# A change to a kernel

A Trainium2 kernel in raw Bass. Each change is traced through the code before it is run; then its result is given, and at the end why.

## The inputs

From the reference program:

~~~python
kernel_name = 'mk_decoder_preln_d4_seqx_r8_a9a95b'
~~~

The reference program's inputs, by name, type and shape:

~~~text
x: float32 [8, 256, 128]
ctx_1024: float32 [8, 256, 128]
fside_BxSxS2_0: float32 [8, 256, 256]
mask_BxSxS2_ik1: int32 [8, 256, 256]
mask_Bx1xSxS2_ik1: int32 [8, 1, 256, 256]
L0_attn_Wq: float32 [128, 128]
L0_attn_bq: float32 [128]
L0_attn_Wk: float32 [128, 128]
L0_attn_bk: float32 [128]
L0_attn_Wv: float32 [128, 128]
L0_attn_bv: float32 [128]
L0_attn_Wo: float32 [128, 128]
L0_attn_bo: float32 [128]
L0_attn_token_positions: int32 [256]
L0_xattn_wq_k: float32 [128, 128]
L0_xattn_wq_b: float32 [128]
L0_xattn_wk_k: float32 [128, 128]
L0_xattn_wk_b: float32 [128]
L0_xattn_wv_k: float32 [128, 128]
L0_xattn_wv_b: float32 [128]
L0_xattn_wo_k: float32 [128, 128]
L0_xattn_wo_b: float32 [128]
L0_ffn_centroids: float32 [8, 128]
L0_ffn_w1: float32 [8, 128, 512]
L0_ffn_b1: float32 [8, 512]
L0_ffn_w2: float32 [8, 512, 128]
L0_ffn_b2: float32 [8, 128]
L0_ffn_gamma: float32 [8, 128]
L0_ffn_beta: float32 [8, 128]
L1_attn_W_q: float32 [128, 128]
L1_attn_W_k: float32 [128, 128]
L1_attn_W_v: float32 [128, 128]
L1_attn_W_o: float32 [128, 128]
L1_xattn_WQ: float32 [128, 128]
L1_xattn_bQ: float32 [128]
L1_xattn_WK: float32 [128, 128]
L1_xattn_bK: float32 [128]
L1_xattn_WV: float32 [128, 128]
L1_xattn_bV: float32 [128]
L1_xattn_WO: float32 [128, 128]
L1_xattn_bO: float32 [128]
L1_ffn_w_gate: float32 [128, 8]
L1_ffn_b_gate: float32 [8]
L1_ffn_W1: float32 [8, 128, 512]
L1_ffn_b1: float32 [8, 512]
L1_ffn_W2: float32 [8, 512, 128]
L1_ffn_b2: float32 [8, 128]
L2_attn_norm_weight: float32 [128]
L2_attn_w_qkv: float32 [384, 128]
L2_attn_temperature: float32 [8, 1, 1]
L2_attn_w_out: float32 [128, 128]
L2_xattn_Wq: float32 [128, 128]
L2_xattn_Wk: float32 [128, 128]
L2_xattn_Wv: float32 [128, 128]
L2_ffn_Wr: float32 [8, 128]
L2_ffn_br: float32 [8]
L2_ffn_W1: float32 [8, 512, 128]
L2_ffn_b1: float32 [8, 512]
L2_ffn_W2: float32 [8, 128, 512]
L2_ffn_b2: float32 [8, 128]
L3_attn_W_in: float32 [642, 128]
L3_attn_conv_w: float32 [384, 1, 4]
L3_attn_conv_b: float32 [384]
L3_attn_A_log: float32 [2]
L3_attn_dt_bias: float32 [2]
L3_attn_D_skip: float32 [2]
L3_attn_W_out: float32 [128, 256]
L3_xattn_Wq: float32 [128, 128]
L3_xattn_bq: float32 [128]
L3_xattn_Wk: float32 [128, 128]
L3_xattn_bk: float32 [128]
L3_xattn_Wv: float32 [128, 128]
L3_xattn_bv: float32 [128]
L3_xattn_Wo: float32 [128, 128]
L3_xattn_bo: float32 [128]
L3_ffn_gate: float32 [8, 128]
L3_ffn_corr_bias: float32 [8]
L3_ffn_w1: float32 [8, 64, 64]
L3_ffn_w2: float32 [8, 64, 64]
L3_ffn_fc1_w: float32 [64, 128]
L3_ffn_fc2_w: float32 [128, 64]
L3_ffn_up_w: float32 [512, 128]
L3_ffn_down_w: float32 [128, 512]
~~~

## The kernel

This version passes the check below. Parts that the changes do not touch are left out, as marked.

~~~python
from contextlib import ExitStack
import concourse.bass as bass
import numpy as np
from concourse import mybir
F32 = mybir.dt.float32
BF16 = mybir.dt.bfloat16
I32 = mybir.dt.int32
ALU = mybir.AluOpType
ACT = mybir.ActivationFunctionType
ENGINE = mybir.EngineType
AX = mybir.AxisListType.X
P = 128
B, S, D = 8, 256, 128
# ... lines 14 to 16 left out
T = NT // P
# ... lines 18 to 20 left out
HP = H // 2
DEPTH = 3
E, F = 8, 512
FC = F // P
BLOCKS = 23
CAP = 2048
SORTED_ROWS = E * CAP + 1024
TAPS = 4
EPS = 1e-5
BIG = 2.0 ** 100
LOWEST = -3.0e38
SLOTS_OF_STACK = 8
NMAX = 3
ATTN = ("L0a", "L0x", "L1a", "L1x", "L3x")
STAGES = ("L0a", "L0x", "L0f", "L1a", "L1x", "L1f", "L2a", "L2x", "L2f", "L3a", "L3x", "L3f")
COMMON = [("ident", P), ("neg_q", P), ("neg_k", P), ("rope_cos", S), ("rope_sin", S), ("tri", P), ("ones", P),
          ("countdown", E), ("numbers", BLOCKS), ("pick_heads", 72), ("token_id", B * TS), ("trash", BLOCKS), ("row_of", 1), ("region", E)]
WEIGHTS = {st: [(f"{st}_{n}", k) for n, k in (
    ("wq", P), ("wqs", P), ("wk", P), ("wks", P), ("wv", P), ("wo", P),
    ("bq", 1), ("bqs", 1), ("bk", 1), ("bks", 1), ("bv", 2 * P), ("bo", P))] for st in ATTN}
WEIGHTS["L0f"] = [("L0_gate", E), ("L0_b1", E * FC), ("L0_b2", E * P), ("L0_gamma", E), ("L0_beta", E)]
WEIGHTS["L1f"] = [("L1_gate", E), ("L1_gate_bias", E), ("L1_b1", E * FC), ("L1_b2", E * P)]
WEIGHTS["L2f"] = [("L2_gate", E), ("L2_gate_bias", E), ("L2_b1", E * FC), ("L2_b2", E * P)]
WEIGHTS["L2a"] = [("L2a_qkv", 3 * P), ("L2a_out", P), ("L2a_norm", 1), ("L2a_temp", 1), ("block_diag", P)]
WEIGHTS["L2x"] = [("L2x_q", P), ("L2x_qs", P), ("L2x_k", P), ("L2x_ks", P), ("L2x_v", P),
                  ("xq_cos", S), ("xq_sin", S), ("xk_cos", S), ("xk_sin", S), ("decay0", S)]
WEIGHTS["L3a"] = [("L3a_z", 2 * P), ("L3a_xs", 2 * P), ("L3a_b", 64), ("L3a_c", 64), ("L3a_dt", 2),
                  ("L3a_taps_xs", TAPS * 2 * P), ("L3a_taps_b", TAPS * 64), ("L3a_taps_c", TAPS * 64),
                  ("L3a_bias_xs", 2), ("L3a_bias_b", 1), ("L3a_bias_c", 1), ("L3a_alog", 2), ("L3a_dtb", 2),
                  ("L3a_skip", 2), ("L3a_out", 2 * P)]
WEIGHTS["L3f"] = [("L3f_gate", E), ("L3f_corr", E), ("L3f_fc1", P), ("L3f_w1", E * 64), ("L3f_w2", 4 * P),
                  ("L3f_fc2", P), ("L3f_up", 4 * P), ("L3f_down", 4 * P), ("pick_pairs", 4 * P)]
def ranges(pairs):
    out, at = {}, 0
    for name, n in pairs:
        out[name] = (at, at + n)
        at += n
    return out
COLS = {}
for _pairs in (COMMON, *WEIGHTS.values()):
    COLS.update(ranges(_pairs))
HOME = {name: k for k, st in enumerate(STAGES) for name, _ in WEIGHTS[st]}
width = lambda pairs: sum(n for _, n in pairs)
STAGE_COLS = max(width(pairs) for pairs in WEIGHTS.values())
KEEP = """x_in w_in stage_w ffn_w0 ffn_w1 ffn_w2 ctx_tok ctx_psum ctx_done rows_zero setup image_set out_done
go_pe go_act go_dve go_pool scattered""".split()
KEEP += [f"y_out{k}" for k in range(4)]
ALL_STAGES = "iter_done dve_step act_step pool_step ln_mv ln_r0 xn_ready xT_psum xT_ready y_psum".split()
PASS_SEMS = {
    "attention": """k_psum q_psum v_psum v_ready k_hi q_hi k_read q_read k_parts q_parts k_image0 k_image1 q_image0 q_image1
        k_stack0_0 k_stack0_1 k_stack1_0 k_stack1_1 k_stack2_0 k_stack2_1
        q_stack0_0 q_stack0_1 q_stack1_0 q_stack1_1 q_stack2_0 q_stack2_1 max_in0 max_in1 mask_in neg_ready gate_in0 gate_in1 gate_in2
# ... lines 73 to 79 stand in the diff
    "retention": "q_psum k_psum v_psum v_ready a_in a_out b_in".split(),
    "state_space": """v_ready tr_psum gexp_in gexp_out z_psum h_raw h_ready a_in a_out b_in b_out c_in c_out
        d_in d_out e_out f_in f_out""".split(),
    "latent_experts": """gate_psum gate_mask maskT_psum maskT_ready gexp_in gexp_out z_psum h_raw g_psum h_ready
        h_used yT_ready a_in a_out b_in b_out c_in""".split(),
}
SEMS = list(dict.fromkeys(KEEP + ALL_STAGES + sum(PASS_SEMS.values(), [])))
class Step:
    def __init__(self, eng, sem):
        self.eng, self.sem, self.n = eng, sem, 0
    def mark(self, ins):
        self.n += 1
        return ins.then_inc(self.sem, 1)
    def __call__(self, ins):
        self.mark(ins)
        self.eng.wait_ge(self.sem, self.n)
class Core:
    def __init__(self, nc, ctx, dram):
        self.nc, self.dram = nc, dram
        self.sem = {n: ctx.enter_context(nc.semaphore(n)) for n in SEMS}
        sb = lambda name, shape, dt=F32: ctx.enter_context(nc.sbuf_tensor(name, shape, dt))
        self.X = sb("X", [P, B * TS, D])
        self.ctxT = sb("ctxT", [P, B * S])
        self.W = sb("W", [P, width(COMMON)])
        self.stage_W = [sb(f"stage_W{k}", [P, STAGE_COLS]) for k in range(2)]
        self.at = 0
        self.ffn = [sb(f"ffn_w{n}_", [P, E * F]) for n in (1, 2)]
        self.ident_b = sb("ident_b", [P, P], BF16)
        self.causal_q = sb("causal_q", [P, S], BF16)
        self.neg_k = sb("neg_k", [P, P], BF16)
        self.tri_b = sb("tri_b", [P, P], BF16)
        self.ones_b = sb("ones_b", [P, P], BF16)
        self.zeros = sb("zeros", [P, 2 * (D + 1)])
        self.n_experts = 0
        self.n_setup = 3
        self.PS = ctx.enter_context(nc.psum_tensor("PS", [P, 8, 512], F32))
    def buffers(self, stack):
        st = STAGES[self.at]
        return lambda name, shape, dt=F32: stack.enter_context(self.nc.sbuf_tensor(f"{st}_{name}", shape, dt))
    def w(self, name, rows=P):
        a, b = COLS[name]
        src = self.W if name in dict(COMMON) else self.stage_W[HOME[name] % 2]
        return src[0:rows, a:b]
def load_next_weights(core, sp):
    if core.at + 1 < len(STAGES):
        st = STAGES[core.at + 1]
        sp.dma_start(core.stage_W[(core.at + 1) % 2][:, 0:width(WEIGHTS[st])], core.dram[f"small_{st}"])\
            .then_inc(core.sem["stage_w"], 16)
def await_next_weights(core, sp):
    if core.at + 1 < len(STAGES):
        sp.wait_ge(core.sem["stage_w"], 16 * (core.at + 2))
def end_pass(core, eng, go):
# ... lines 132 to 140 left out
def ln_buffers(core, c, tiles=T, turned=True):
# ... lines 142 to 146 left out
def tokens_of(core, it):
    return core.X[:, bass.ds(it * T, T), :]
def dve_norm_stats(core, dve, step, L, src, n, tiles, slot=0, rms=False, eps=EPS):
# ... lines 150 to 161 left out
def dve_norm_apply(core, dve, step, L, src, dst, ready, n, tiles, slot=0, rms=False):
# ... lines 163 to 174 left out
def dve_layernorm(core, dve, step, L, src, dst, ready, n=0, rms=False, eps=EPS, tiles=T):
    dve_norm_stats(core, dve, step, L, src, n, tiles, n, rms, eps)
    dve_norm_apply(core, dve, step, L, src, dst, ready, n, tiles, n, rms)
def act_layernorm(core, act, step, L, n=0, slot=None):
# ... lines 179 to 193 left out
def dve_residual(core, dve, it, add, wait, base=None):
# ... lines 195 to 197 left out
def attention(core, sts):
    nc, s, PS, w = core.nc, core.sem, core.PS, core.w
# ... lines 200 to 238 left out
    with ExitStack() as c:
# ... lines 240 to 271 left out
        core.n_setup = set_up
# ... lines 273 to 287 left out
        with nc.Block() as block:
# ... lines 289 to 445 left out
            def _(pe):
# ... lines 447 to 503 left out
                def times_wo(i, bank, n):
# ... lines 505 to 510 left out
                    ins.then_inc(s["y_psum"], 1)
# ... lines 512 to 616 left out
            def _(act):
# ... lines 618 to 635 left out
                for n in SLOTS:
# ... lines 637 to 670 left out
                    if i is not None:
                        act.wait_ge(s["aT_psum"], i + 1)
                        if i > 0:
                            act.wait_ge(s["y_psum"], i)
# ... lines 675 to 684 left out
            def _(dve):
# ... lines 686 to 747 left out
                for n in SLOTS:
# ... lines 749 to 781 left out
                    i = at(n, K + 1)
                    if i is not None and items[i][0] in ROPE:
                        rotate(i, "k", f_bank(K))
                    i = at(n, K + 2)
                    if i is not None and items[i][0] not in ROPE:
                        take_rest(i, "k", f_bank(K))
                    i = at(n, Q + 1)
                    if i is not None and items[i][0] in ROPE:
                        rotate(i, "q", f_bank(Q))
                    i = at(n, Q + 2)
                    if i is not None and items[i][0] not in ROPE:
                        take_rest(i, "q", f_bank(Q))
                    i = at(n, K_CUT)
                    if i is not None and i < EARLY:
                        cut(dve, v, step, i, items[i][0], "k")
                    i = at(n, Q_CUT)
                    if i is not None and i < EARLY:
                        cut(dve, v, step, i, items[i][0], "q")
                    i = at(n, V + 1)
                    if i is not None:
                        take_v(i, f_bank(V))
                    i = at(n, SEL + 1)
                    if i is not None:
                        dve.wait_ge(s["heads_psum"], i + 1)
                        v.reciprocal(rden[:, :].unsqueeze(2), heads()[:, :, DH:DH + 1]).then_inc(s["den_done"], 1)
                    i = at(n, SEL + 2)
                    if i is not None:
                        dve.wait_ge(s["den_done"], i + 1)
                        if i > 0:
                            dve.wait_ge(s["aT_psum"], i)
                        v.tensor_tensor(A[:, :, :].rearrange("p t (h d) -> p (t h) d", h=H), heads()[:, :, 0:DH],
                                        rden[:, :].unsqueeze(2).broadcast_to([P, TS * H, DH]), ALU.mult)\
                            .then_inc(s["a_ready"], 1)
                    i = at(n, Y + 1)
                    if i is not None:
                        st, b = items[i]
                        x = core.X[:, b * TS:(b + 1) * TS, :]
                        dve.wait_ge(s["y_psum"], i + 1)
                        if st != "L1a":
                            dve.wait_ge(s["xb_ready"], i - xb_from + 1)
                        v.tensor_tensor(x, PS[:, f_bank(Y), 0:S].rearrange("p (t d) -> p t d", t=TS),
                                        Xb[:, :, :] if st != "L1a" else x, ALU.add).then_inc(s["x_done"], 1)
                end_pass(core, dve, "go_dve")
def experts(core, st):
    nc, s, PS, w = core.nc, core.sem, core.PS, core.w
    ly = st[:2]
    core.n_experts += 1
    nth = core.n_experts
    W1, W2 = core.ffn
    two_norms = st == "L0f"
    TT = ALL_TILES
    QT = 4
# ... lines 834 to 840 stand in the diff
        norms = 2 if two_norms else 1
        st6, mv = sb("st6", [P, norms, TT, 6]), sb("mv", [P, norms, TT, 2])
        var, lnv, r0, nsq, rstd = (sb(n, [P, norms, TT]) for n in ("var", "lnv", "r0", "nsq", "rstd"))
        row = sb("row", [P, TT, D + 1])
        xn = sb("xn", [P, TT, D]) if two_norms else row
        xT = sb("xT", [P, TT * P])
        lg, eq, sc, cum = (sb(n, [P, TT, E]) for n in ("lg", "eq", "sc", "cum"))
        msk = sb("msk", [P, TT, E], BF16)
        mx, mc, gain = (sb(n, [P, TT]) for n in ("mx", "mc", "gain"))
        here, sofar = sb("here", [P, NQ, E]), sb("sofar", [P, NQ, E], BF16)
        posf, pos = sb("posf", [P, TT]), sb("pos", [P, TT], I32)
        tot, nb, jump = sb("tot", [P, E]), sb("nb", [P, E]), sb("jump", [P, E - 1])
        over = sb("over", [P, E, TT])
        ends = [sb(f"ends{k}", [P, E // 2 + E]) for k in range(2)]
        past, pick = sb("past", [P, BLOCKS, E]), sb("pick", [P, BLOCKS, E - 1])
        ebf, local, left, rowf = (sb(n, [P, BLOCKS]) for n in ("ebf", "local", "left", "rowf"))
        valid, home = sb("valid", [P, BLOCKS]), sb("home", [P, BLOCKS])
        out_row = sb("out_row", [P, BLOCKS], I32)
        STEPS = {"one": 1, "chunks": FC, "channels": D, "hidden": F}
        eb = {n: sb(f"eb_{n}", [P, BLOCKS], I32) for n in STEPS}
        first_row = sb("first_row", [P, BLOCKS], I32)
        xs = sb("xs", [P, XS_RING, D + 1])
        xsT = sb("xsT", [P, 2, P])
        w1 = sb("w1", [P, 2, F])
        hT = sb("hT", [P, 2, FC, P])
        ys = sb("ys", [P, YS_RING, D])
        yg = sb("yg", [P, TT, D])
        group = lambda g: slice(g * QT, (g + 1) * QT)
        blocks_out = lambda k, n: 16 * ((nth - 1) * len(range(k, BLOCKS, YS_RING)) + n)
        if two_norms:
            NORMED = ((0, 0), (0, 1), (1, 0), (1, 1), (0, 2), (1, 2), (0, 3), (1, 3))
            ROOTS_FIRST = ((0, 1, 2), (3, 4), (5, 6), (7,))
        else:
            NORMED = ((0, 0), (0, 1), (0, 2), (0, 3))
            ROOTS_FIRST = ((0, 1), (2,), (3,), ())
        def registers(tile, a, b, engine, top):
            return nc.values_load_multi_w_load_instructions(tile[0:1, a:b], engines=(engine,), min_val=0, max_val=top)[1]
        with nc.Block() as block:
            @block.sync
            def _(sp):
                load_next_weights(core, sp)
                sp.wait_ge(s["scattered"], 16 * TT * nth)
                sp.wait_ge(s["plan_ready"], len(STEPS) + 1)
                for a, b in HALVES:
                    rows = registers(first_row, a, b, ENGINE.SP, (E - 1) * CAP + (BLOCKS - 1) * P)
                    for j in range(a, b):
                        if j >= XS_RING:
                            sp.wait_ge(s["out_row"], j - XS_RING + 1)
                        sp.dma_start(xs[:, j % XS_RING, :], core.dram["sorted_in"][bass.ds(rows[j - a], P), :])\
                            .then_inc(s[f"xs_in{j % XS_RING}"], 16)
                for k in range(YS_RING):
                    sp.wait_ge(s[f"y_out{k}"], blocks_out(k, len(range(k, BLOCKS, YS_RING))))
# ... lines 893 to 898 left out
            def _(pool):
# ... lines 900 to 903 left out
                for g in range(NQ):
                    pool.wait_ge(s["pos_ready"], g + 1)
                    pool.wait_ge(s["row_ready"], g + 1)
                    for t in range(g * QT, (g + 1) * QT):
                        pool.indirect_dma_start(core.dram["sorted_in"], bass.IndirectOffsetOnAxis(pos[:, t:t + 1], 0),
                                                row[:, t, :], None).then_inc(s["scattered"], 16)
                for j in range(BLOCKS):
                    pool.wait_ge(s["out_row"], j + 1)
                    pool.wait_ge(s["y_ready"], j + 1)
                    pool.indirect_dma_start(core.dram["by_token"], bass.IndirectOffsetOnAxis(out_row[:, j:j + 1], 0),
                                            ys[:, j % YS_RING, :], None).then_inc(s[f"y_out{j % YS_RING}"], 16)
                end_pass(core, pool, "go_pool")
            @block.tensor
            def _(pe):
                mm, tr = nc.tensor.matmul, nc.tensor.transpose
                free = dict(skip_group_check=True)
                def turn_group(g):
                    pe.wait_ge(s["xn_ready" if two_norms else "row_ready"], g + 1)
                    for t in range(QT):
                        ins = tr(PS[:, XT_BANK + g, t * P:(t + 1) * P], xn[:, g * QT + t, 0:D], w("ident"))
                    ins.then_inc(s["xT_psum"], 1)
                def gate_group(g):
                    pe.wait_ge(s["xT_ready"], g + 1)
                    if g >= 2:
                        pe.wait_ge(s["lg_ready"], g - 1)
                    for t in range(QT):
                        ins = mm(PS[:, GATE_BANK + g % 2, t * E:(t + 1) * E], xT[:, (g * QT + t) * P:(g * QT + t + 1) * P],
                                 w(f"{ly}_gate"), start=(t == 0), stop=True, **free)
                    ins.then_inc(s["gate_psum"], 1)
                def count_group(g):
                    pe.wait_ge(s["gate_mask"], g + 1)
                    if g >= 2:
                        pe.wait_ge(s["cum_used"], g - 1)
                    o = PS[:, CUM_BANK + g % 2, 0:QT * E].rearrange("p (t e) -> p t e", t=QT)
                    ins = mm(o, core.tri_b[:, :], msk[:, group(g), :], start=True, stop=True, **free)
                    for t in range(QT - 1):
                        later = QT - 1 - t
                        ins = mm(o[:, t + 1:QT, :], core.ones_b[:, :],
                                 msk[:, g * QT + t, :].unsqueeze(1).broadcast_to([P, later, E]), start=False, stop=True, **free)
                    if g > 0:
                        ins = mm(o, core.ones_b[:, :], sofar[:, g - 1, :].unsqueeze(1).broadcast_to([P, QT, E]),
                                 start=False, stop=True, **free)
                    ins.then_inc(s["cum_psum"], 1)
                for g in range(NQ + 1):
                    if g < NQ:
                        turn_group(g)
                    if g >= 1:
                        gate_group(g - 1)
                        count_group(g - 1)
                pe.wait_ge(s["sofar_ready"], NQ)
                mm(PS[:, GATE_BANK, 0:E], core.ones_b[:, :], sofar[:, NQ - 1, :], start=True, stop=True, **free)\
                    .then_inc(s["tot_psum"], 1)
                pe.wait_ge(s["plan_ready"], len(STEPS) + 1)
                pe.wait_ge(s[f"ffn_w{ly[1]}"], 32)
                regs = []
                def turn(j):
                    pe.wait_ge(s[f"xs_in{j % XS_RING}"], 16 * (j // XS_RING + 1))
                    if j >= 2:
                        pe.wait_ge(s["xsT_ready"], j - 1)
                    tr(PS[:, X_BANK + j % 2, 0:P], xs[:, j % XS_RING, 0:D], w("ident")).then_inc(s["xsT_psum"], 1)
                def first(j):
# ... lines 965 to 977 stand in the diff
                        ins = mm(PS[:, Y_BANK + j % 2, 0:P], hT[:, j % 2, ch, :],
                                 W2[:, bass.ds(regs[j] + ch * P, P)], start=(ch == 0), stop=(ch == FC - 1), **free)
                    ins.then_inc(s["y_psum"], 1)
                for j in range(BLOCKS + 2):
                    if j < BLOCKS:
                        turn(j)
                    if 1 <= j <= BLOCKS:
                        first(j - 1)
                    if j >= 2:
                        for a, b in HALVES:
                            if j - 2 == a:
                                regs += list(registers(eb["hidden"], a, b, ENGINE.PE, (E - 1) * F))
                        second(j - 2)
                end_pass(core, pe, "go_pe")
            @block.scalar
            def _(act):
                a = nc.scalar.activation
                step = Step(act, s["act_step"])
                def root(n, k, g):
                    act.wait_ge(s["ln_mv"], n + 1)
                    step(a(lnv[:, k, group(g)], var[:, k, group(g)], ACT.Ln))
                    a(r0[:, k, group(g)], lnv[:, k, group(g)], ACT.Exp, scale=-0.5).then_inc(s["ln_r0"], 1)
                for g in range(NQ):
                    for n in ROOTS_FIRST[g]:
                        root(n, *NORMED[n])
                    act_copy(core, act, xT[:, g * QT * P:(g + 1) * QT * P], PS[:, XT_BANK + g, :], s["xT_psum"], g + 1, s["xT_ready"])
                act.wait_ge(s["plan_ready"], len(STEPS) + 1)
                if st == "L1f":
                    act.wait_ge(s["gexp_in"], 1)
                    a(sc[:, :, :], eq[:, :, :], ACT.Exp).then_inc(s["gexp_out"], 1)
                if st == "L0f":
                    act.wait_ge(s["gexp_in"], 1)
                    a(gain[:, :], mx[:, :], ACT.Exp, scale=-1.0).then_inc(s["gexp_out"], 1)
                for lo, hi in HALVES:
                    chunk = registers(eb["chunks"], lo, hi, ENGINE.Activation, (E - 1) * FC)
                    for j in range(lo, hi):
# ... lines 1014 to 1020 stand in the diff
            @block.vector
            def _(dve):
                v = nc.vector
                bc = lambda ap, n=TT: ap.unsqueeze(2).broadcast_to([P, n, E])
                bt = lambda ap, n=TT: ap.unsqueeze(1).broadcast_to([P, n, E])
                step = Step(dve, s["dve_step"])
                tile = lambda t: core.X[:, t, :]
                def stats(k, g):
                    src = tile if k == 0 else lambda t: xn[:, t, 0:D]
                    for t in range(g * QT, (g + 1) * QT):
                        step.mark(v.bn_stats(st6[:, k, t, :], src(t)))
                    dve.wait_ge(s["dve_step"], step.n)
                    for t in range(g * QT, (g + 1) * QT):
                        step.mark(v.bn_aggr(mv[:, k, t, :], st6[:, k, t, :]))
                    dve.wait_ge(s["dve_step"], step.n)
                    v.tensor_scalar(var[:, k, group(g)], mv[:, k, group(g), 1], EPS, None, ALU.add).then_inc(s["ln_mv"], 1)
                def apply(k, g, ready):
                    dve.wait_ge(s["ln_r0"], NORMED.index((k, g)) + 1)
                    q = group(g)
                    step(v.tensor_tensor(nsq[:, k, q], r0[:, k, q], r0[:, k, q], ALU.mult))
                    step(v.tensor_tensor(nsq[:, k, q], nsq[:, k, q], var[:, k, q], ALU.mult))
                    step(v.tensor_scalar(nsq[:, k, q], nsq[:, k, q], -0.5, 1.5, ALU.mult, ALU.add))
                    step(v.tensor_tensor(rstd[:, k, q], r0[:, k, q], nsq[:, k, q], ALU.mult))
                    for t in range(g * QT, (g + 1) * QT):
                        src, dst = (tile(t), xn) if k == 0 else (xn[:, t, 0:D], row)
                        ins = v.tensor_scalar(dst[:, t, 0:D], src, mv[:, k, t, 0:1], rstd[:, k, t:t + 1], ALU.subtract, ALU.mult)
                    ins.then_inc(s[ready], 1)
                    if k == 0 and two_norms:
                        dve.wait_ge(s[ready], g + 1)
                def route(g):
                    q = group(g)
                    dve.wait_ge(s["gate_psum"], g + 1)
                    logits = PS[:, GATE_BANK + g % 2, 0:QT * E].rearrange("p (t e) -> p t e", t=QT)
                    if ly == "L0":
                        v.tensor_copy(lg[:, q, :], logits).then_inc(s["lg_ready"], 1)
                    else:
                        v.tensor_tensor(lg[:, q, :], logits, bt(w(f"{ly}_gate_bias"), QT), ALU.add).then_inc(s["lg_ready"], 1)
                    dve.wait_ge(s["lg_ready"], g + 1)
                    step(v.tensor_reduce(mx[:, q], lg[:, q, :], AX, ALU.max))
                    step(v.tensor_tensor(eq[:, q, :], lg[:, q, :], bc(mx[:, q], QT), ALU.is_equal))
                    step(v.tensor_tensor(sc[:, q, :], eq[:, q, :], bt(w("countdown"), QT), ALU.mult))
                    step(v.tensor_reduce(mc[:, q], sc[:, q, :], AX, ALU.max))
                    v.tensor_tensor(msk[:, q, :], sc[:, q, :], bc(mc[:, q], QT), ALU.is_equal).then_inc(s["gate_mask"], 1)
                    dve.wait_ge(s["gate_mask"], g + 1)
                    step(v.tensor_reduce(here[:, g, :], msk[:, q, :].rearrange("p t e -> p e t"), AX, ALU.add))
                    if g == 0:
                        v.tensor_copy(sofar[:, g, :], here[:, g, :]).then_inc(s["sofar_ready"], 1)
                    else:
                        v.tensor_tensor(sofar[:, g, :], here[:, g, :], sofar[:, g - 1, :], ALU.add).then_inc(s["sofar_ready"], 1)
                    dve.wait_ge(s["sofar_ready"], g + 1)
                def place(g):
                    q = group(g)
# ... lines 1073 to 1079 left out
                v.tensor_copy(row[:, :, D:D + 1], w("token_id").unsqueeze(2)).then_inc(s["id_ready"], 1)
                dve.wait_ge(s["id_ready"], 1)
# ... lines 1082 to 1084 left out
                    if two_norms:
                        apply(0, g, "xn_ready")
                        stats(1, g)
                    else:
                        apply(0, g, "row_ready")
                    if g > 0:
                        route(g - 1)
                    if g > 0 and g + 1 < NQ:
                        stats(0, g + 1)
                    if two_norms:
                        apply(1, g, "row_ready")
                    if g > 0:
                        place(g - 1)
                route(NQ - 1)
                place(NQ - 1)
                dve.wait_ge(s["pads"], 2)
                dve.wait_ge(s["tot_psum"], 1)
                step(v.tensor_copy(tot[:, :], PS[:, GATE_BANK, 0:E]))
                step(v.tensor_scalar(nb[:, :], tot[:, :], 1.0 / P, None, ALU.mult))
                step(v.tensor_tensor(over[:, :, :], nb[:, :].unsqueeze(2).broadcast_to([P, E, TT]),
                                     w("numbers")[:, 0:TT].unsqueeze(1).broadcast_to([P, E, TT]), ALU.is_gt))
                step(v.tensor_reduce(ends[0][:, E // 2:], over[:, :, :], AX, ALU.add))
                step(v.tensor_copy(nb[:, :], ends[0][:, E // 2:]))
                m = 0
                for shift in (1, 2, 4):
                    step(v.tensor_tensor(ends[1 - m][:, E // 2:], ends[m][:, E // 2:],
                                         ends[m][:, E // 2 - shift:E // 2 + E - shift], ALU.add))
                    m = 1 - m
                step(v.tensor_tensor(past[:, :, :], ends[m][:, E // 2:].unsqueeze(1).broadcast_to([P, BLOCKS, E]),
                                     w("numbers")[:, 0:BLOCKS].unsqueeze(2).broadcast_to([P, BLOCKS, E]), ALU.is_le))
                step(v.tensor_reduce(ebf[:, :], past[:, :, :], AX, ALU.add))
                step(v.tensor_scalar(ebf[:, :], ebf[:, :], float(E - 1), None, ALU.min))
                step(v.tensor_tensor(pick[:, :, :], past[:, :, 0:E - 1],
                                     nb[:, 0:E - 1].unsqueeze(1).broadcast_to([P, BLOCKS, E - 1]), ALU.mult))
                step(v.tensor_reduce(local[:, :], pick[:, :, :], AX, ALU.add))
                step(v.tensor_tensor(local[:, :], w("numbers")[:, 0:BLOCKS], local[:, :], ALU.subtract))
                step(v.tensor_scalar(rowf[:, :], ebf[:, :], float(CAP), None, ALU.mult))
                v.scalar_tensor_tensor(first_row[:, :], local[:, :], float(P), rowf[:, :], ALU.mult, ALU.add)\
                    .then_inc(s["plan_ready"], 1)
                for n, k in STEPS.items():
                    v.tensor_scalar(eb[n][:, :], ebf[:, :], float(k), None, ALU.mult).then_inc(s["plan_ready"], 1)
                step(v.tensor_tensor(jump[:, :], tot[:, 1:E], tot[:, 0:E - 1], ALU.subtract))
                step(v.tensor_tensor(pick[:, :, :], past[:, :, 0:E - 1],
                                     jump[:, :].unsqueeze(1).broadcast_to([P, BLOCKS, E - 1]), ALU.mult))
                step(v.tensor_reduce(left[:, :], pick[:, :, :], AX, ALU.add))
                step(v.scalar_tensor_tensor(left[:, :], local[:, :], -float(P), left[:, :], ALU.mult, ALU.add))
                step(v.tensor_scalar(left[:, :], left[:, :], tot[:, 0:1], w("row_of"), ALU.add, ALU.subtract))
                step(v.tensor_scalar(valid[:, :], left[:, :], 0.0, None, ALU.is_gt))
                if st == "L0f":
                    step(v.tensor_scalar(mx[:, :], mx[:, :], -80.0, None, ALU.max))
                    v.tensor_copy(mc[:, :], mx[:, :]).then_inc(s["gexp_in"], 1)
                if st == "L1f":
# ... lines 1137 to 1143 stand in the diff
                    v.tensor_copy(w1[:, j % 2, :], W1[:, bass.ds(regs["hidden"][j], F)]).then_inc(s["w1_ready"], 1)
                    dve.wait_ge(s["xsT_psum"], j + 1)
                    turned = PS[:, X_BANK + j % 2, 0:P]
                    if two_norms:
                        one = regs["one"][j]
                        v.tensor_scalar(xsT[:, j % 2, :], turned, w("L0_gamma")[:, bass.ds(one, 1)],
                                        w("L0_beta")[:, bass.ds(one, 1)], ALU.mult, ALU.add).then_inc(s["xsT_ready"], 1)
                    else:
                        v.tensor_copy(xsT[:, j % 2, :], turned).then_inc(s["xsT_ready"], 1)
# ... lines 1153 to 1158 stand in the diff
                        dve.wait_ge(s[f"y_out{j % YS_RING}"], blocks_out(j % YS_RING, j // YS_RING))
                    v.tensor_tensor(ys[:, j % YS_RING, :], PS[:, Y_BANK + j % 2, 0:P],
                                    w(f"{ly}_b2")[:, bass.ds(regs["channels"][j], D)], ALU.add).then_inc(s["y_ready"], 1)
                for j in range(BLOCKS + 2):
                    for a, b in HALVES:
                        if j == a:
# ... lines 1165 to 1170 stand in the diff
                        take_block(j)
                    if j == 0 and st == "L0f":
                        dve.wait_ge(s["gexp_out"], 1)
                        step(v.tensor_scalar(gain[:, :], gain[:, :], 1.0, None, ALU.add))
                        step(v.reciprocal(gain[:, :], gain[:, :]))
                    if j == 0 and st == "L1f":
# ... lines 1177 to 1182 stand in the diff
                    q = group(g)
                    dve.wait_ge(s[f"yg_in{g}"], 16)
                    if st == "L2f":
                        v.tensor_tensor(core.X[:, q, :], core.X[:, q, :], yg[:, q, :], ALU.add)
                    for t in range(g * QT, (g + 1) * QT):
                        if st == "L1f":
                            v.scalar_tensor_tensor(tile(t), yg[:, t, :], gain[:, t:t + 1], tile(t), ALU.mult, ALU.add)
                        if st == "L0f":
                            step.mark(v.scalar_tensor_tensor(yg[:, t, :], yg[:, t, :], gain[:, t:t + 1], xn[:, t, 0:D],
                                                             ALU.mult, ALU.add))
                    if st == "L0f":
                        dve.wait_ge(s["dve_step"], step.n)
                        v.tensor_tensor(core.X[:, q, :], core.X[:, q, :], yg[:, q, :], ALU.add)
                end_pass(core, dve, "go_dve")
def load_ffn(core, eng, ly):
    for n in (0, 1):
        eng.dma_start(core.ffn[n][:, :], core.dram[f"{ly}_ffn{n + 1}"]).then_inc(core.sem[f"ffn_w{ly[1]}"], 16)
def channel_attention(core):
    nc, s, PS, w = core.nc, core.sem, core.PS, core.w
    with ExitStack() as c:
        sb = core.buffers(c)
        L = ln_buffers(core, c, ALL_TILES)
        f2 = sb("f2", [P, ALL_TILES, D])
        et = sb("et", [P, 1])
        junk = sb("junk", [P, S])
        ss, lns, rs, us = (sb(n, [P, 2, NSEQ]) for n in ("ss", "lns", "rs", "us"))
        qk = sb("qk", [P, 2, NT])
        qkt = sb("qkt", [P, 2, NT])
        vT = sb("vT", [P, NT])
        sm, ex, en = (sb(n, [P, NSEQ, P]) for n in ("sm", "ex", "en"))
        rm, rd = sb("rm", [P, NSEQ]), sb("rd", [P, NSEQ])
        aT = sb("aT", [P, NSEQ, P])
        oT = sb("oT", [P, NT])
        TINY, UP = 1e-24, 2.0 ** 20
        with nc.Block() as block:
            @block.sync
            def _(sp):
                load_next_weights(core, sp)
                load_ffn(core, sp, "L2")
                end_pass_sync(core, sp, "channel_attention")
                with sp.Fori(0, NPASS) as it:
                    end_pass_sync(core, sp, "channel_attention")
                await_next_weights(core, sp)
            @block.gpsimd
            def _(pool):
                end_pass(core, pool, "go_pool")
                with pool.Fori(0, NPASS) as it:
                    end_pass(core, pool, "go_pool")
            @block.tensor
            def _(pe):
                mm, tr = nc.tensor.matmul, nc.tensor.transpose
                free = dict(skip_group_check=True)
# ... lines 1235 to 1237 left out
                with pe.Fori(0, NPASS) as it:
                    xT = L["xT"][:, bass.ds(it * NT, NT)]
# ... lines 1240 to 1268 left out
                    ins.then_inc(s["y_psum"], 1)
                    end_pass(core, pe, "go_pe")
            @block.scalar
            def _(act):
# ... lines 1273 to 1281 left out
                with act.Fori(0, NPASS) as it:
# ... lines 1283 to 1297 left out
                    act.wait_ge(s["gexp_in"], 1)
                    a(ex[:, :, :], sm[:, :, :], ACT.Exp).then_inc(s["gexp_out"], 1)
# ... lines 1300 to 1304 left out
            def _(dve):
# ... lines 1306 to 1312 left out
                with dve.Fori(0, NPASS) as it:
# ... lines 1314 to 1332 left out
                    v.tensor_tensor(sm[:, :, :], sm[:, :, :], rm[:, :].unsqueeze(2).broadcast_to([P, NSEQ, P]),
                                    ALU.subtract).then_inc(s["gexp_in"], 1)
                    dve.wait_ge(s["gexp_out"], 1)
# ... lines 1336 to 1339 left out
                    dve_residual(core, dve, it, PS[:, 0, :], s["y_psum"])
                    end_pass(core, dve, "go_dve")
def retention(core):
    nc, s, PS, w = core.nc, core.sem, core.PS, core.w
    with ExitStack() as c:
# ... lines 1345 to 1350 left out
        with nc.Block() as block:
# ... lines 1352 to 1364 left out
            def _(pe):
# ... lines 1366 to 1374 left out
                with pe.Fori(0, NPASS) as it:
                    part = bass.ds(it * NT, NT)
# ... lines 1377 to 1389 left out
                    for b in range(NSEQ):
                        for tt in range(TS):
                            t = b * TS + tt
                            o = PS[:, 7, t * P:(t + 1) * P]
                            ins = mm(o, D0[:, b, tt * P:(tt + 1) * P], V[:, bass.ds(it * T + b * TS, 1), :].rearrange("p a d -> p (a d)"), start=(t == 0),
                                     stop=(tt == 0), **free)
                            if tt == 1:
                                ins = mm(o, D1[:, b, :], V[:, bass.ds(it * T + b * TS + 1, 1), :].rearrange("p a d -> p (a d)"), start=False, stop=True, **free)
                    ins.then_inc(s["y_psum"], 1)
# ... lines 1399 to 1412 left out
            def _(dve):
# ... lines 1414 to 1419 left out
                with dve.Fori(0, NPASS) as it:
# ... lines 1421 to 1431 left out
                    dve_residual(core, dve, it, PS[:, 7, :], s["y_psum"])
                    end_pass(core, dve, "go_dve")
def state_space(core):
    nc, s, PS, w = core.nc, core.sem, core.PS, core.w
    NH = 2
    PAD = TAPS - 1
    QW = S + P
    with ExitStack() as c:
# ... lines 1440 to 1449 left out
        dt, nv, av, u, w1, dd, ez, q1, dA = (sb(n, [P, T, NH]) for n in
                                             ("dt", "nv", "av", "u", "w1", "dd", "ez", "q1", "dA"))
# ... lines 1452 to 1462 left out
        with nc.Block() as block:
# ... lines 1464 to 1487 left out
            def _(pe):
# ... lines 1489 to 1499 left out
                with pe.Fori(0, NPASS) as it:
                    seqs = bass.ds(it * NSEQ, NSEQ)
# ... lines 1502 to 1540 left out
                    pe.wait_ge(s["h_ready"], 2 * NSEQ * NH)
# ... lines 1542 to 1554 left out
                    ins.then_inc(s["y_psum"], 1)
                    end_pass(core, pe, "go_pe")
            @block.scalar
            def _(act):
# ... lines 1559 to 1567 left out
                with act.Fori(0, NPASS) as it:
                    nc.scalar.preload_act_table_set("natural_log_exp_and_others")
                    a(An[:, :], w("L3a_alog"), ACT.Exp).then_inc(s["a_in"], 1)
                    act.wait_ge(s["gexp_in"], 1)
                    a(u[:, :, :], av[:, :, :], ACT.Exp, scale=-1.0).then_inc(s["gexp_out"], 1)
                    act.wait_ge(s["gexp_in"], 2)
                    a(q1[:, :, :], w1[:, :, :], ACT.Ln).then_inc(s["gexp_out"], 1)
# ... lines 1575 to 1593 left out
            def _(dve):
# ... lines 1595 to 1601 left out
                with dve.Fori(0, NPASS) as it:
                    step = Step(dve, s["dve_step"])
                    step(v.tensor_copy(dt[:, :, :], raw[:, bass.ds(it * T, T), :]))
                    step(v.tensor_scalar(nv[:, :, :], dt[:, :, :], -1.0, None, ALU.mult))
                    v.tensor_tensor(av[:, :, :], dt[:, :, :], nv[:, :, :], ALU.max).then_inc(s["gexp_in"], 1)
                    dve.wait_ge(s["gexp_out"], 1)
                    v.tensor_scalar(w1[:, :, :], u[:, :, :], 1.0, None, ALU.add).then_inc(s["gexp_in"], 1)
                    dve.wait_ge(s["gexp_in"], 2)
                    step(v.tensor_scalar(dd[:, :, :], w1[:, :, :], 1.0, None, ALU.subtract))
# ... lines 1611 to 1613 left out
                    dve.wait_ge(s["gexp_out"], 2)
# ... lines 1615 to 1638 left out
                    for b in range(NSEQ):
                        dve.wait_ge(s["d_in"], b + 1)
                        for h in range(NH):
                            v.scalar_tensor_tensor(Wk[:, b, h, 0:S], Lx[:, b, h, 0:S], dt[:, b * TS, h:h + 1],
                                                   Gm0[:, b, :], ALU.mult, ALU.mult).then_inc(s["h_ready"], 1)
                            v.scalar_tensor_tensor(Wk[:, b, h, S:QW], Lx[:, b, h, S:QW], dt[:, b * TS + 1, h:h + 1],
                                                   Gm1[:, b, :], ALU.mult, ALU.mult).then_inc(s["h_ready"], 1)
# ... lines 1646 to 1650 left out
                    dve_residual(core, dve, it, PS[:, 2, :], s["y_psum"])
                    end_pass(core, dve, "go_dve")
def latent_experts(core):
    nc, s, PS, w = core.nc, core.sem, core.PS, core.w
# ... lines 1655 to 1657 left out
    with ExitStack() as c:
# ... lines 1659 to 1670 left out
        with nc.Block() as block:
# ... lines 1672 to 1685 left out
            def _(pe):
# ... lines 1687 to 1700 left out
                with pe.Fori(0, NPASS) as it:
                    part = bass.ds(it * NT, NT)
                    mm(PS[:, 4, :], w("L3f_fc1"), L["xT"][:, part], start=True, stop=True, **free).then_inc(s["a_out"], 1)
                    def second(i):
                        k = ORDER[i]
                        pe.wait_ge(s["h_ready"], i + 1)
# ... lines 1707 to 1713 left out
                    for i, k in enumerate(ORDER):
                        if i >= RING:
                            pe.wait_ge(s["h_raw"], i - RING + 1)
                        if k < NR:
                            if k == 0:
                                pe.wait_ge(s["a_in"], 1)
                            if k >= 2:
                                pe.wait_ge(s["h_ready"], i - 1)
# ... lines 1722 to 1737 left out
                    ins.then_inc(s["y_psum"], 1)
                    end_pass(core, pe, "go_pe")
            @block.scalar
            def _(act):
# ... lines 1742 to 1746 left out
                act.wait_ge(s["gexp_in"], 1)
                a(sg[:, :, :], sf[:, :, :], ACT.Exp, scale=-1.0).then_inc(s["gexp_out"], 1)
# ... lines 1749 to 1753 left out
                with act.Fori(0, NPASS) as it:
                    act_copy(core, act, lat[:, :], PS[:, 4, :], s["a_out"], 1, s["a_in"])
                    for i, k in enumerate(ORDER):
                        act.wait_ge(s["z_psum"], i + 1)
                        if i >= RING:
                            act.wait_ge(s["h_ready"], i - RING + 1)
# ... lines 1760 to 1764 left out
            def _(dve):
# ... lines 1766 to 1768 left out
                def hidden(dve, i):
# ... lines 1770 to 1779 left out
                    v.tensor_tensor(hm[:, i % RING, :], hs[:, i % RING, :], other[:, i % RING, :], ALU.mult)\
                        .then_inc(s["h_ready"], 1)
# ... lines 1782 to 1791 left out
                v.tensor_scalar(sf[:, :, :], PS[:, 6, 0:ALL_TILES * E].rearrange("p (t e) -> p t e", t=ALL_TILES), -80.0, None, ALU.max)\
                    .then_inc(s["gexp_in"], 1)
                dve.wait_ge(s["gexp_out"], 1)
# ... lines 1795 to 1817 left out
                with dve.Fori(0, NPASS) as it:
                    for i in range(NK):
                        hidden(dve, i)
                    dve_residual(core, dve, it, PS[:, 0, :], s["y_psum"])
# ... lines 1822 to 1824 left out
    nc, s, PS, w = core.nc, core.sem, core.PS, core.w
# ... lines 1826 to 1891 left out
        core = Core(nc, ctx, dram)
        start(core)
        for core.at, st in enumerate(STAGES):
# ... lines 1895 to 1905 left out
def tables():
# ... lines 1907 to 1918 left out
    t["trash"] = np.arange(BLOCKS, dtype=f)[None, :] * f(P) + r.astype(f) + f(B * S)
    t["region"] = np.tile(np.arange(E, dtype=f) * f(CAP) - f(1), (P, 1))
    t["numbers"] = np.tile(np.arange(BLOCKS, dtype=f), (P, 1))
# ... lines 1922 to 1932 left out
    ch = np.arange(P)
# ... lines 1934 to 1939 left out
    for q, sc in (("q", scale), ("k", f(1) / scale)):
        co = (np.cos(ang) * sc).astype(f)[:, ch // 2].T
        si = (np.sin(ang) * sc).astype(f)[:, ch // 2].T
        t[f"x{q}_cos"] = co
        t[f"x{q}_sin"] = np.where(ch[:, None] % 2 == 0, -si, si)
# ... lines 1945 to 1947 left out
def lay_out(i):
# ... lines 1949 to 1981 left out
    chunked = lambda b: b.reshape(E, FC, P).transpose(2, 0, 1).reshape(P, E * FC)
# ... lines 1983 to 2018 left out
    second = lambda x: np.ascontiguousarray(x.reshape(E, FC, P, D).transpose(2, 0, 1, 3).reshape(P, E * F))
# ... lines 2020 to 2030 left out
def kernel(**inputs):
# ... lines 2032 to 2041 left out
    dram["by_token"] = nc.dram_tensor("by_token", (B * S + BLOCKS * P, D), F32, kind="Internal").ap()
# ... lines 2043 to 2045 left out
~~~

## The check

Each version is built for the chip and then run in the instruction-level simulator with its race detector on. The run must end, and the outputs must be finite and agree with the reference within bounds. A version can fail by a data race, a semaphore race, a deadlock, NaN or inf, wrong values, a read of memory that it has not written, or a refusal by the build. The simulator fills memory that was never written with NaN and refuses most reads of bytes that still belong to an earlier tile. The race detector takes semaphore waits and drains, with what follows from them, as order. Queue order serves between TensorE's matmuls and transposes, except in the row-tile case below; on another engine it does not order a compute instruction's write after an earlier compute instruction's read, whatever the distance. It also counts as data races, when nothing orders them, two engines on one PSUM bank and 32-partition quadrant, reads included; two matmuls from different row tiles of one tiling mode into one bank and quadrant; and two Pool instructions in which different Q7 cores both read or both write the same 16 partitions, the cores being counted from each operand's start partition. A wait on an engine's compute instruction covers its earlier compute instructions. Most reads of SBUF or PSUM bytes last written under another tensor's name are refused, padding included.

## Change 1, to the kernel above

~~~diff
--- before.py
+++ after.py
@@ -73,7 +73,7 @@
         s_psum s_max m_parts mT_psum mT_ready st_psum p_ready pg_dve pg_pool pv_done o_out heads_psum den_done a_ready
         aT_psum aT_ready xb_ready x_done ln_stats ln_sum ln_var ln_log""".split(),
     "experts": """row_ready gate_psum lg_ready gate_mask sofar_ready cum_psum cum_used pos_ready tot_psum plan_ready pads
-        id_ready gexp_in gexp_out xsT_psum xsT_ready w1_ready h_psum h_ready y_ready out_row""".split()
+        id_ready gexp_in gexp_out xsT_psum xsT_ready w1_ready h_psum h_ready h_last last_psum y_ready out_row""".split()
         + [f"xs_in{k}" for k in range(6)] + [f"yg_in{k}" for k in range(4)],
     "channel_attention": """xh_ready q_psum v_ready gexp_in gexp_out a_in a_out b_in b_out c_in c_out d_in d_out
         e_in f_in f_out""".split(),
@@ -834,7 +834,7 @@
     NQ = TT // QT
     XS_RING, YS_RING = 6, 4
     XT_BANK, GATE_BANK, CUM_BANK = 0, 4, 6
-    X_BANK, H_BANK, Y_BANK = 0, 2, 4
+    X_BANK, H_BANK, Y_BANK, LAST_BANK = 0, 2, 4, 6
     HALVES = ((0, 12), (12, BLOCKS))
     with ExitStack() as c:
         sb = core.buffers(c)
@@ -965,13 +965,17 @@
                     pe.wait_ge(s["w1_ready"], j + 1)
                     pe.wait_ge(s["xsT_ready"], j + 1)
                     if j >= 2:
-                        pe.wait_ge(s["h_ready"], FC * (j - 1))
-                    for ch in range(FC):
+                        pe.wait_ge(s["h_ready"], (FC - 1) * (j - 1))
+                        pe.wait_ge(s["h_last"], j - 1)
+                    mm(PS[:, LAST_BANK + j % 2, 0:P], w1[:, j % 2, (FC - 1) * P:FC * P], xsT[:, j % 2, :],
+                       start=True, stop=True, **free).then_inc(s["last_psum"], 1)
+                    for ch in range(FC - 1):
                         ins = mm(PS[:, H_BANK + j % 2, ch * P:(ch + 1) * P], w1[:, j % 2, ch * P:(ch + 1) * P], xsT[:, j % 2, :],
                                  start=(ch == 0), stop=True, **free)
                     ins.then_inc(s["h_psum"], 1)
                 def second(j):
-                    pe.wait_ge(s["h_ready"], FC * (j + 1))
+                    pe.wait_ge(s["h_ready"], (FC - 1) * (j + 1))
+                    pe.wait_ge(s["h_last"], j + 1)
                     if j >= 2:
                         pe.wait_ge(s["y_ready"], j - 1)
                     for ch in range(FC):
@@ -1014,7 +1018,7 @@
                         act.wait_ge(s["h_psum"], j + 1)
                         if j >= 2:
                             act.wait_ge(s["y_psum"], j - 1)
-                        for ch in range(FC):
+                        for ch in range(FC - 1):
                             a(hT[:, j % 2, ch, :], PS[:, H_BANK + j % 2, ch * P:(ch + 1) * P], ACT.Relu,
                               bias=w(f"{ly}_b1")[:, bass.ds(chunk[j - lo] + ch, 1)]).then_inc(s["h_ready"], 1)
                 end_pass(core, act, "go_act")
@@ -1137,7 +1141,7 @@
                     v.tensor_tensor(eq[:, :, :], lg[:, :, :], bc(mx[:, :]), ALU.subtract).then_inc(s["gexp_in"], 1)
                 dve.wait_ge(s["plan_ready"], len(STEPS) + 1)
                 dve.wait_ge(s[f"ffn_w{ly[1]}"], 32)
-                regs = {"hidden": [], "channels": [], "one": []}
+                regs = {"hidden": [], "channels": [], "one": [], "chunks": []}
                 def take_block(j):
                     if j >= 2:
                         dve.wait_ge(s["h_psum"], j - 1)
@@ -1153,6 +1157,13 @@
                     step(v.scalar_tensor_tensor(home[:, j:j + 1], xs[:, j % XS_RING, D:D + 1], w("trash")[:, j:j + 1], valid[:, j:j + 1],
                                                 ALU.subtract, ALU.mult))
                     v.tensor_scalar(out_row[:, j:j + 1], home[:, j:j + 1], w("trash")[:, j:j + 1], None, ALU.add).then_inc(s["out_row"], 1)
+                def last_relu(j):
+                    dve.wait_ge(s["last_psum"], j + 1)
+                    if j >= 2:
+                        dve.wait_ge(s["y_psum"], j - 1)
+                    v.tensor_scalar(hT[:, j % 2, FC - 1, :], PS[:, LAST_BANK + j % 2, 0:P],
+                                    w(f"{ly}_b1")[:, bass.ds(regs["chunks"][j] + (FC - 1), 1)], 0.0, ALU.add, ALU.max)\
+                        .then_inc(s["h_last"], 1)
                 def add_bias(j):
                     dve.wait_ge(s["y_psum"], j + 1)
                     if j >= YS_RING:
@@ -1165,6 +1176,8 @@
                             regs["hidden"] += list(registers(eb["hidden"], a, b, ENGINE.DVE, (E - 1) * F))
                             if two_norms:
                                 regs["one"] += list(registers(eb["one"], a, b, ENGINE.DVE, E - 1))
+                        if j - 1 == a:
+                            regs["chunks"] += list(registers(eb["chunks"], a, b, ENGINE.DVE, (E - 1) * FC))
                         if j - 2 == a:
                             regs["channels"] += list(registers(eb["channels"], a, b, ENGINE.DVE, (E - 1) * D))
                     if j < BLOCKS:
@@ -1177,6 +1190,8 @@
                         dve.wait_ge(s["gexp_out"], 1)
                         step(v.tensor_reduce(gain[:, :], sc[:, :, :], AX, ALU.add))
                         step(v.reciprocal(gain[:, :], gain[:, :]))
+                    if 1 <= j <= BLOCKS:
+                        last_relu(j - 1)
                     if j >= 2:
                         add_bias(j - 2)
                 for g in range(NQ):
~~~

### Trace

1. The hunks in order.
 - `PASS_SEMS["experts"]` gains `h_last` and `last_psum`.
 - `LAST_BANK = 6` is added: PSUM banks 6 and 7, columns 0 to 127.
 - `first(j)`: the `h_ready` wait drops to 3 per block and an `h_last` wait is added. Chunk 3 goes to bank 6 + j%2 with its own increment, and chunks 0 to 2 stay in bank 2 + j%2.
 - `second(j)`: waits on `h_ready` 3(j+1) and `h_last` j+1.
 - ScalarE relu loop: three chunks instead of four.
 - `regs` gains `chunks`.
 - `last_relu(j)` on VectorE: reads bank 6 + j%2 and the b1 column, writes `hT[:, j % 2, 3, :]`.
 - `chunks` registers are loaded at j = 1 and j = 13.
 - `last_relu(j - 1)` is called between `take_block(j)` and `add_bias(j-2)`.

2. Who used banks 6 and 7 before? `CUM_BANK + g % 2` uses both for groups 0 to 3, written by TensorE and read by VectorE in `place`. TensorE passes `plan_ready >= len(STEPS) + 1` = 5 before any block matmul. All five increments are issued on VectorE after `place(NQ - 1)`, and a wait on an engine's compute instruction covers its earlier compute instructions. The cum reads are therefore finished. In the block phase X holds 0 and 1, H 2 and 3, Y 4 and 5, LAST 6 and 7, so no bank is shared.

3. Can TensorE write a LAST bank that VectorE is reading?
 - j=0 writes bank 6 and j=1 writes bank 7, with no reuse yet.
 - j=2 writes bank 6 after `h_last >= 1`, which is `last_relu(0)` complete.
 - j=12 writes bank 6 after `h_last >= 11`, blocks 0 to 10, the last reader of bank 6 being block 10.
 - j=22 waits for 21, blocks 0 to 20.
 VectorE reads block j only after `last_psum >= j+1`, and that increment sits on the matmul itself. The next block's matmul is in the other bank. Closed both ways.

4. ScalarE counts. It increments 3 per block.
 - `first(2)` waits for 3, block 0.
 - `first(12)` waits for 33, blocks 0 to 10.
 - `second(0)` waits for 3, and `second(22)` waits for 69 = 3 × 23, the exact total.
 H bank reuse stays protected, and no wait exceeds what is issued.

5. w1 and xsT slots. Does `take_block(j)`, which waits on `h_psum >= j - 1`, still protect them from the moved chunk? `first(j-2)` issues the LAST matmul before chunks 0 to 2, with `h_psum` on the last of these. The Trainium skill's tensor engine page says matmuls start and complete in program order, so `h_psum` covers the LAST matmul too. For take_block(2), `h_psum >= 1` means all four reads of slot 0 are done. The extra matmul's place, before chunks 0 to 2, closes it.

6. hT slot. `last_relu(j)` for j >= 2 waits on `y_psum >= j - 1`, so `second(j-2)`, the last reader of slot j%2, is complete. For j=2 this is `y_psum >= 1`. That `second` itself waited on `h_last`, so the VectorE write of the same slot two blocks before is ordered as well. ScalarE writes chunks 0 to 2 only, disjoint from chunk 3. `second(j)` reads all four chunks after both waits, so every byte has a writer under the name hT. Blocks 0 and 1 are first writes in this pass.

7. Deadlock. TensorE trip j runs turn(j), first(j-1), second(j-2). VectorE trip j runs take_block(j), last_relu(j-1), add_bias(j-2).
 - Trip 0: turn(0), then take_block(0).
 - Trip 1: take_block(1) needs turn(1). last_relu(0) needs first(0), whose w1 and xsT came from take_block(0).
 - Trip 2: take_block(2) needs turn(2), behind first(0), and `h_psum >= 1`, already due. last_relu(1) needs first(1), whose inputs came from take_block(1). add_bias(0) needs second(0), which needs last_relu(0) from trip 1.
 - Trip 12: take_block(12) needs turn(12), behind second(9), which needs last_relu(9) from trip 10. last_relu(11) needs `y_psum >= 10`, second(9). first(11) needs `h_last >= 10`, from trip 10. add_bias(10) needs last_relu(10), from trip 11.
 - Trip 23: last_relu(22) needs first(22), which needs `h_last >= 21`, from trip 22.
 - Trip 24: second(22) needs `h_last` 23, and add_bias(22) follows.
 Would placing it after `take_block` hold something up? No: turn(j) precedes first(j-1) on TensorE and needs xsT from trip j-2. No cycle forms. The xs ring needs `out_row` from six blocks before, already issued.

8. Registers and indices. At j=1 the entries chunks[0..11] are loaded, then last_relu(0) uses [0]. At j=12 last_relu(11) uses [11]. At j=13, 11 more are loaded before last_relu(12) uses [12]. The table `eb["chunks"]` is covered by the VectorE wait on `plan_ready`. Largest column: 28 + 3 = 31, inside E*FC = 32. Is there room for 12 more values? In L0f, VectorE then holds up to four sets of 12, which is 48 counted without release and about 43 live after trip 2. The Trainium skill does not say how many registers an engine has. Nothing printed shows a limit crossed, so this remains a residual doubt.

9. Operands. `tensor_scalar` reads PSUM fp32 as its single tensor input, takes a [P,1] fp32 pointer scalar and an immediate 0.0, and writes fp32 SBUF. The vector engine page of the Trainium skill allows both scalar kinds, and the PSUM page lets VectorE read that memory. All start at partition 0. ADD then MAX with 0 gives relu(x + b), which is what the ScalarE Relu with bias gave. The matmul output is 128 fp32 columns in one bank with `start=True`; it clears only its own bank's bits, and nothing accumulates there.

10. Semaphores. `h_last` has one incrementer, VectorE; `last_psum` has one, TensorE. Their final waits, 23 each, precede the respective `end_pass`. The clearing code is left out, but both names are in the pass's list. Two more names are small against the 256 on the core, of which some are reserved.

11. Weighing. The riskiest new access is the LAST matmul's read of w1 and xsT against `take_block`, closed by `ins.then_inc(s["h_psum"], 1)` standing after it in TensorE order. The hT overwrite is closed by `dve.wait_ge(s["y_psum"], j - 1)`. The register budget lacks a printed closing line. The forecast is that the version passes.

Verdict before the run: it passes the check (chance of passing: 88 in 100).

### Result

The version passed the check.

## Why change 1 passed

A near version failed with a data race:

~~~text
PsumBankConflict: PSUM bank conflict (core 0): DVE READ(PS) and the earlier Activation READ(PS) both use PSUM bank 2, partitions 0-31, and nothing orders them: the earlier instruction is Activation instruction #412 and engine DVE is only synchronized with Activation instructions through #409.
Prior Instruction I-9311 : ACT Activation out=[dt.float32@L0f_hT_set+256:[[1024, 128], [1, 128]]] in=[dt.float32@PS_set+1280:[[4096, 128], [1, 128]], dt.float32@stage_W0_set:R[Activation_tmp_9309][[2832, 128], [1, 1]], 1, 0] func=ActivationFunctionType.Relu  update:S[h_ready]++1
[cut]
~~~

From that version to this one:

~~~diff
--- before.py
+++ after.py
@@ -74,5 +74,5 @@
         aT_psum aT_ready xb_ready x_done ln_stats ln_sum ln_var ln_log""".split(),
     "experts": """row_ready gate_psum lg_ready gate_mask sofar_ready cum_psum cum_used pos_ready tot_psum plan_ready pads
-        id_ready gexp_in gexp_out xsT_psum xsT_ready w1_ready h_psum h_ready h_last y_ready out_row""".split()
+        id_ready gexp_in gexp_out xsT_psum xsT_ready w1_ready h_psum h_ready h_last last_psum y_ready out_row""".split()
         + [f"xs_in{k}" for k in range(6)] + [f"yg_in{k}" for k in range(4)],
     "channel_attention": """xh_ready q_psum v_ready gexp_in gexp_out a_in a_out b_in b_out c_in c_out d_in d_out
@@ -835,5 +835,5 @@
     XS_RING, YS_RING = 6, 4
     XT_BANK, GATE_BANK, CUM_BANK = 0, 4, 6
-    X_BANK, H_BANK, Y_BANK = 0, 2, 4
+    X_BANK, H_BANK, Y_BANK, LAST_BANK = 0, 2, 4, 6
     HALVES = ((0, 12), (12, BLOCKS))
     with ExitStack() as c:
@@ -968,5 +968,7 @@
                         pe.wait_ge(s["h_ready"], (FC - 1) * (j - 1))
                         pe.wait_ge(s["h_last"], j - 1)
-                    for ch in range(FC):
+                    mm(PS[:, LAST_BANK + j % 2, 0:P], w1[:, j % 2, (FC - 1) * P:FC * P], xsT[:, j % 2, :],
+                       start=True, stop=True, **free).then_inc(s["last_psum"], 1)
+                    for ch in range(FC - 1):
                         ins = mm(PS[:, H_BANK + j % 2, ch * P:(ch + 1) * P], w1[:, j % 2, ch * P:(ch + 1) * P], xsT[:, j % 2, :],
                                  start=(ch == 0), stop=True, **free)
@@ -1157,8 +1159,8 @@
                     v.tensor_scalar(out_row[:, j:j + 1], home[:, j:j + 1], w("trash")[:, j:j + 1], None, ALU.add).then_inc(s["out_row"], 1)
                 def last_relu(j):
-                    dve.wait_ge(s["h_psum"], j + 1)
+                    dve.wait_ge(s["last_psum"], j + 1)
                     if j >= 2:
                         dve.wait_ge(s["y_psum"], j - 1)
-                    v.tensor_scalar(hT[:, j % 2, FC - 1, :], PS[:, H_BANK + j % 2, (FC - 1) * P:FC * P],
+                    v.tensor_scalar(hT[:, j % 2, FC - 1, :], PS[:, LAST_BANK + j % 2, 0:P],
                                     w(f"{ly}_b1")[:, bass.ds(regs["chunks"][j] + (FC - 1), 1)], 0.0, ALU.add, ALU.max)\
                         .then_inc(s["h_last"], 1)
~~~

The riskiest place is VectorE taking over the fourth relu while ScalarE evacuates the other three chunks of the same block.

The near version left chunk 3 in `PS[:, H_BANK + j % 2, (FC - 1) * P:FC * P]` and waited on `h_psum`, which also releases ScalarE. Its message names a VectorE read of bank 2 against Activation #412. That instruction reads PS at element 1280 = 2 * 512 + 256, chunk 2, while VectorE was synchronized only through #409. The columns differ, yet one bank and quadrant conflict, reads against reads included. The message and the Trainium skill's PSUM page agree on this.

In this version the fourth matmul writes `PS[:, LAST_BANK + j % 2, 0:P]`, bank 6 or 7, and VectorE reads it after `last_psum`. ScalarE stays in banks 2 and 3. `pe.wait_ge(s["h_last"], j - 1)` holds back reuse of a LAST bank, and the earlier count matmuls and VectorE instructions precede `plan_ready`.

The new matmul stands before the one carrying `h_psum`. Matmuls complete in program order, so `take_block` still waits for every read of its `w1` and `xsT` slots.

On a chip. No chip run of this version is shown, and a pass in the simulator leaves that open.

The trace in hindsight. Steps 2 and 3 decide it: separate banks, guarded by `last_psum` and `h_last`; step 5 closes the operand slots.

Step 7 is false in "needs `h_last >= 21`, from trip 22": the 21st increment is `last_relu(20)`, trip 21. The no-cycle result stands.

Step 8 is false in "about 43 live after trip 2": 43 (10 + 10 + 11 + 12) is right after the channels load in trip 2, before that trip's uses. After trip 2 it is 9 + 9 + 10 + 11 = 39.

Step 2 partly rests on the left-out body of `place`, though all of it is issued before `plan_ready`. The pass settles the register doubt for this build; the semaphore clearing stays unprinted.

To carry over. When part of a PSUM evacuation moves from ScalarE to VectorE, check that the two engines' reads fall in different banks (or quadrants) or are ordered, even where their columns are disjoint. Check also that the semaphore guarding shared matmul operands still sits on the last matmul that reads them, or on a later one.
